# A change to a kernel

A Trainium2 kernel in raw Bass for eight cores. Each change is traced through the code before it is run; then its result is given, and at the end why.

## The inputs

The reference program's inputs, by name, type and shape, before any split over the cores:

~~~text
x: float32 [2, 512, 512]
ctx_2048: float32 [2, 1024, 512]
pos_BxS2: int32 [2, 1024]
itok_BxS_4096_4607: int32 [2, 512]
L0_xattn_Wq: float32 [2048, 512]
L0_xattn_Wk: float32 [512, 512]
L0_xattn_Wv: float32 [512, 512]
L0_xattn_Wo: float32 [512, 2048]
L0_xattn_q_norm_w: float32 [128]
L0_xattn_k_norm_w: float32 [128]
L0_ffn_gate_w: float32 [8, 512]
L0_ffn_w1: float32 [8, 352, 512]
L0_ffn_w2: float32 [8, 512, 352]
L0_ffn_w3: float32 [8, 352, 512]
L0_ffn_sw1: float32 [352, 512]
L0_ffn_sw2: float32 [512, 352]
L0_ffn_sw3: float32 [352, 512]
L0_ffn_expert_bias: float32 [8]
~~~

## The kernel

This version passes the check below. Parts that the changes do not touch are left out, as marked.

~~~python
from contextlib import ExitStack
import numpy as np
from concourse import mybir
F32, F32R, BF16, I32 = mybir.dt.float32, mybir.dt.float32r, mybir.dt.bfloat16, mybir.dt.int32
ACT, ALU, AX = mybir.ActivationFunctionType, mybir.AluOpType, mybir.AxisListType
CORES = 8
P = 128
B, S, D = 2, 512, 512
CTX = 1024
H, KVH, HD = 16, 4, 128
REP = H // KVH
DC = D // P
XB, CB = S // P, CTX // P
KT = XB + CB
# ... lines 15 to 21 left out
E, TOP_K, F = 8, 2, 352
NF = -(-F // P)
FP = NF * P
# ... lines 25 to 29 left out
SLOT = {i: (2 if i in (OWN, LAST) else i % 2 if i < OWN else (i - 1) % 2) for i in range(KT)}
# ... lines 31 to 41 left out
FIRST_MAXIMA = [((0, 4), (h, h + 1)) for h in range(REP)] + [((4, 8), (h, h + 1)) for h in range(REP)] + [
    (tiles, heads) for tiles in ((8, 10), (10, KT)) for heads in ((0, 2), (2, 4))]
NMAX = KC * REP
assert len(FIRST_MAXIMA) == NMAX
X_FREE = 8
MAXIMA_IN = (2, 2, 1, 2, 0, 1, 2, 2)
MAXIMA = {kt: tuple(range(sum(MAXIMA_IN[:kt]), sum(MAXIMA_IN[:kt + 1]))) for kt in range(KT)}
STEPS = KVH * KT
RING = 3
ANGLE_PARTS = (slice(0, 2), slice(2, 6), slice(6, KT))
# ... lines 52 to 58 stand in the diff
    left, parts = 2 * np.pi, []
    for _ in range(3):
        e = np.floor(np.log2(left)) - 7
        part = np.floor(left / 2.0 ** e) * 2.0 ** e
        parts.append(float(part))
        left -= part
# ... lines 65 to 74 left out
    g, kt = divmod(s, KT)
    return (KT - 1) * g + max(kt, 1)
def build(nc, x, ctxt, pos, wk, wv, wq, wo, normw, inv_freq, ident, wexp, sw13, sw2, gate, expert_bias, before, out):
    with ExitStack() as top:
        def sem(name):
            return top.enter_context(nc.semaphore(name))
        def sb(name, shape, dt=F32):
            return top.enter_context(nc.sbuf_tensor(name, shape, dt))
        def overlaid(name, shape):
            with nc.sbuf_tensor(name + "_plain", shape, F32) as plain:
                pass
            with nc.sbuf_tensor(name + "_16", shape[:-1] + [2 * shape[-1]], BF16) as short:
                pass
            return plain, sb(name, shape, F32R), short
        KV_G = 4 * KEYS
        kv_plain, kv, kv_16 = overlaid("kv", [P, KVH, KV_G])
# ... lines 91 to 93 left out
        xres = sb("xres", [P, D])
        idt = sb("idt", [P, P])
        ones = sb("ones", [P, P])
        minus = sb("minus", [P, P], F32R)
        gatew = sb("gatew", [P, DC, E])
        ebias = sb("ebias", [P, E])
        earlier = sb("earlier", [P, E, E])
        mhalf = sb("mhalf", [P, REP])
        posi = sb("posi", [P, KT], I32)
        posf = sb("posf", [P, KT])
        invf = sb("invf", [P, HALF])
        stats = sb("stats", [P, XB + len(HALVES), 6])
        mv = sb("mv", [P, XB + 1, 2])
        vare = sb("vare", [P, XB + 1])
        rstd = sb("rstd", [P, XB + 1])
        ss = sb("ss", [P, 2, REP])
        sse = sb("sse", [P, 2, REP])
# ... lines 111 to 121 stand in the diff
        WORK = 22912
        work_plain, work, work_16 = overlaid("work", [P, WORK])
        def part(at, n, dt=F32):
            if dt == BF16:
                return work_16[:, 2 * at:2 * (at + n)]
            return (work if dt == F32R else work_plain)[:, at:at + n]
        W = DC * 512
        wkv = part(0, 4 * W, F32R).rearrange("p (k j c d) -> p k j c d", k=2, j=2, c=DC)
        wqs = part(4 * W, 2 * W, F32R).rearrange("p (j c d) -> p j c d", j=2, c=DC)
        at = 6 * W
        st = part(at, 3 * 2 * D, F32R).rearrange("p (s j c k) -> p s j c k", s=3, j=2, c=DC)
        at += 6 * D
        kn = part(at, 2 * 512).rearrange("p (j d) -> p j d", j=2)
# ... lines 135 to 148 left out
        xring = part(at, 2 * D).rearrange("p (j d) -> p j d", j=2)
        at += 2 * D
        assert at <= WORK
        ang, turns = [q_plain[:, g, :, :].rearrange("p j k -> p (j k)")[:, 0:KT * HALF]
                      .rearrange("p (t d) -> p t d", t=KT) for g in (2, 1)]
        craw = q_plain[:, KVH - 1, :, :].rearrange("p j (c k) -> p j c k", c=DC)
        wraw = [kv_plain[:, :, k * KEYS + CB * P:(k + 1) * KEYS] for k in (2, 3)]
        at = 0
        p = part(at, RING * 512).rearrange("p (j k) -> p j k", j=RING)
        at += RING * 512
        ph = part(at, RING * 512, F32R).rearrange("p (j k) -> p j k", j=RING)
        at += RING * 512
# ... lines 161 to 167 stand in the diff
        at += 1024
        acc = part(at, 2 * 512).rearrange("p (j k) -> p j k", j=2)
        hs_split = part(at, 2 * FP, F32R).rearrange("p (j k) -> p j k", j=2)
# ... lines 171 to 185 stand in the diff
        EXPERT_AFTER = [-1, -1] + [(2 * W_OUT + (e + 1) * W_EXP // 2 - 1) // KV_G for e in range(E - 2)]
        sws, sw_low = [part(at, 2 * DC * FP, dt).rearrange("p (k c f) -> p k c f", k=2, c=DC) for dt in (F32, F32R)]
        sw_high = q[:, :, :, :].rearrange("p g j k -> p (g j k)")[:, 0:2 * DC * FP]\
            .rearrange("p (k c f) -> p k c f", k=2, c=DC)
        assert 2 * DC * FP <= (KVH - 1) * 2 * REP * P
# ... lines 191 to 198 stand in the diff
        at += D
        xt = part(at, D).rearrange("p (c k) -> p c k", c=DC)
        at += D
        diag_w = part(at, E * P).rearrange("p (e k) -> p e k", e=E)
        at += E * P
        sil = part(at, 2 * FP).rearrange("p (j k) -> p j k", j=2)
        at += 2 * FP
        hs = part(at, FP)
        at += FP
        xe = part(at, D, BF16).rearrange("p (j c k) -> p j c k", j=2, c=DC)
# ... lines 209 to 214 stand in the diff
        ps_s, ps_acc, ps_o, ps_gr, ps_m = [banks[:, j] for j in range(RING)], banks[:, 3], banks[:, 4], banks[:, 5], \
            [banks[:, j] for j in (6, 7)]
        ps_sums = [ps_gr] * (KVH - 1) + [ps_acc]
        ps_1, ps_3 = [banks[:, j] for j in (0, 2)], [banks[:, j] for j in (1, 6)]
        ps_y, ps_xt, ps_gate, ps_wb = banks[:, 4], [banks[:, j] for j in (5, 3)], banks[:, 6], \
            [banks[:, j] for j in (7, 3)]
        ps_h, ps_last = banks[:, 5], [banks[:, j] for j in (5, 3)]
        const_loaded, nw_loaded, small_loaded = sem("const_loaded"), sem("nw_loaded"), sem("small_loaded")
        idt_loaded = sem("idt_loaded")
        wk_loaded = [sem(f"wk_loaded{c}") for c in range(DC)]
        wv_loaded = [sem(f"wv_loaded{c}") for c in range(DC)]
        wq_loaded = [sem(f"wq_loaded{j}") for j in range(2)]
        c_loaded = [sem(f"c_loaded{j}") for j in range(2)]
        x_loaded = [sem(f"x_loaded{j}") for j in range(XB)]
        wo_loaded = [sem(f"wo_loaded{j}") for j in range(2)]
        sw_loaded = sem("sw_loaded")
        expert_loaded = [sem(f"expert_loaded{e}") for e in range(E)]
        stored = sem("stored")
        pos_f, ang_step, half_ready, sin_ready, sin_squared, cos_ready = (
            sem("pos_f"), sem("ang_step"), sem("half_ready"), sem("sin_ready"), sem("sin_squared"), sem("cos_ready"))
        made, nw_rot, tabs_done = sem("made"), sem("nw_rot"), sem("tabs_done")
        w_high, w_low, st_high, st_low = sem("w_high"), sem("w_low"), sem("st_high"), sem("st_low")
        wv_low = [sem(f"wv_low{j}") for j in range(2)]
        wq_low = [sem(f"wq_low{j}") for j in range(2)]
        stat_done, mv_done, vare_done, rstd_done = sem("stat_done"), sem("mv_done"), sem("vare_done"), sem("rstd_done")
        xn_done, x_turned = sem("xn_done"), sem("x_turned")
        unit_mm, v_mm = sem("unit_mm"), sem("v_mm")
        kn_copied, squared, rms_eps, rms_done = sem("kn_copied"), sem("squared"), sem("rms_eps"), sem("rms_done")
        direct_done, rot_done = sem("direct_done"), sem("rot_done")
        unit_turned, k_high, k_low, v_high, v_low = (
# ... lines 245 to 259 stand in the diff
        xe_done, up_mm, silu_done, h_done, down_mm, y_added = (
            sem("xe_done"), sem("up_mm"), sem("silu_done"), sem("h_done"), sem("down_mm"), sem("y_added"))
        def per_head(ap):
            return ap.rearrange("p (h d) -> p h d", d=HD)
        def tile_of(kind, i):
            if kind == "k":
                cols = slice(i * P, (i + 1) * P)
                return kh[:, :, cols], kl[:, :, cols]
            return per_head(q[:, i, 0]), per_head(q[:, i, 1])
        def diagonal(eng, dst, values, n):
# ... lines 270 to 286 stand in the diff
            return ps_p[PROJ.index((kind, i)) % len(ps_p)]
        def table(kind, i):
            return tabs[:, 2 if kind == "q" else i % 2]
        def tables_made(kind, i):
            return OWN + 2 if kind == "q" else i + 1 + (i > OWN)
        with nc.Block() as block:
            @block.sync
            def _(sp):
                def load_c(j):
                    if j >= 2:
                        sp.wait_ge(st_low, C_TILES[j - 2] + 1)
                    sp.dma_start(craw[:, j % 2], ctxt[j]).then_inc(c_loaded[j % 2], 16)
                def load_wq(g):
                    if g < 2:
                        for done, pieces in ((w_low, DC),) if g == 0 else ((wv_low[0], DC // 2), (wv_low[1], DC // 2)):
                            sp.wait_ge(done, pieces)
                    else:
                        for done in wq_low:
                            sp.wait_ge(done, DC // 2 * (g - 1))
                    sp.dma_start(wraw[g % 2], wq[g]).then_inc(wq_loaded[g % 2], 16)
                load_c(0)
                for c in range(DC):
                    sp.dma_start(wraw[0][:, c], wk[:, c]).then_inc(wk_loaded[c], 16)
                sp.dma_start(posi[:, :], pos).then_inc(const_loaded, 16)
                sp.dma_start(invf[:, :], inv_freq).then_inc(const_loaded, 16)
                load_c(1)
                sp.dma_start(nw[:, :, 0, :], normw).then_inc(nw_loaded, 16)
                for c in range(DC):
                    sp.dma_start(wraw[1][:, c], wv[:, c]).then_inc(wv_loaded[c], 16)
                sp.dma_start(xres[:, :], x[:, 0]).then_inc(x_loaded[0], 16)
                sp.dma_start(idt[:, :], ident).then_inc(idt_loaded, 16)
# ... lines 318 to 320 left out
                sp.dma_start(xring[:, 1], x[:, 1]).then_inc(x_loaded[1], 16)
                load_wq(1)
                sp.dma_start(gatew[:, :, :], gate).then_inc(small_loaded, 16)
                sp.dma_start(ebias[:, :], expert_bias).then_inc(small_loaded, 16)
                sp.dma_start(earlier[:, :, :], before).then_inc(small_loaded, 16)
                load_c(4)
                sp.wait_ge(x_turned, 1)
                sp.dma_start(xring[:, 0], x[:, 2]).then_inc(x_loaded[2], 16)
# ... lines 329 to 333 left out
                sp.wait_ge(x_turned, 2)
                sp.dma_start(xring[:, 1], x[:, 3]).then_inc(x_loaded[3], 16)
                sp.wait_ge(v_mm, KT)
                for g in range(2):
                    sp.dma_start(wos[:, g], wo[g]).then_inc(wo_loaded[g], 16)
                sp.wait_ge(unit_turned, NU)
                sp.wait_ge(squared, REP * NU)
                sp.wait_ge(x_turned, XB)
# ... lines 342 to 348 stand in the diff
                    sp.dma_start(out[:, cols], xres[:, cols]).then_inc(stored, 16)
                sp.wait_ge(stored, 16 * len(HALVES))
            @block.tensor
            def _(pe):
                def project(kind, i, first=0, last=DC):
                    n = PROJ.index((kind, i))
# ... lines 355 to 366 left out
                    high, low = st[:, SLOT[tile], 0], st[:, SLOT[tile], 1]
# ... lines 368 to 376 left out
                    for c in range(first, last):
                        mm = pe.matmul(ps, low[:, c], weights[:, 0, c], start=False, stop=(c == DC - 1))
                    if last == DC:
                        mm.then_inc(v_mm if kind == "v" else unit_mm, 1)
                def first_keys():
                    ps, weights = bank("k", 0), wkv[:, 0]
                    high, low = st[:, SLOT[0], 0], st[:, SLOT[0], 1]
# ... lines 384 to 388 left out
                    for c in range(DC):
                        pe.matmul(ps, low[:, c], weights[:, 0, c], start=False, stop=False)
                        pe.wait_ge(w_low, c + 1)
                        mm = pe.matmul(ps, high[:, c], weights[:, 1, c], start=False, stop=(c == DC - 1))
                    mm.then_inc(unit_mm, 1)
                def turn(kind, i):
# ... lines 395 to 401 left out
                    for h in range(REP):
# ... lines 403 to 405 left out
                        mm = pe.matmul(ps_t[u % 2][:, cols], ks[:, u % 2, cols], idt[:, :], start=False, stop=True,
                                       is_transpose=True)
                    mm.then_inc(unit_turned, 1)
                def turn_x(m):
# ... lines 410 to 414 left out
                    for c in range(DC):
                        cols = slice(c * P, (c + 1) * P)
                        mm = pe.transpose(ps_x[:, cols], xring[:, m % 2, cols], idt[:, :])
                    mm.then_inc(x_turned, 1)
                def maxima(g, k):
# ... lines 420 to 427 left out
                    for h in range(*heads):
                        at = (h - heads[0]) * n
                        mm = pe.matmul(ps_m[max_bank(j)][:, at:at + n], q[:, g, 0, h * P:(h + 1) * P],
                                       kh[:, g, first * P:last * P], start=True, stop=True)
                    mm.then_inc(max_mm, 1)
# ... lines 433 to 448 left out
                def shift(s):
                    g = s // KT
                    pe.wait_ge(diagm_done, g + 1)
                    pe.matmul(ps_s[s % RING], minus[:, :], diagm[:, g % 2], start=False, stop=True).then_inc(s_mm, 1)
                def values(s):
                    g, kt = divmod(s, KT)
                    keys = slice(kt * P, (kt + 1) * P)
                    if kt == 0:
                        if g:
                            pe.wait_ge(o_copied, g)
                        else:
                            pe.wait_ge(v_low, KT - 1)
                    elif s == KT - 1:
                        pe.wait_ge(v_low, KT)
                    pe.wait_ge(ph_done, s + 1)
                    pe.matmul(ps_o, vh[:, g, keys], ph[:, s % RING], start=(kt == 0), stop=False)
                    pe.matmul(ps_o, vl[:, g, keys], ph[:, s % RING], start=False, stop=False)
                    pe.wait_ge(pl_done, s + 1)
                    pe.matmul(ps_o, vh[:, g, keys], pl[:, s % RING], start=False, stop=(kt == KT - 1)).then_inc(pv_mm, 1)
# ... lines 468 to 474 stand in the diff
                    mm.then_inc(sums_mm, 1)
                def last_sums():
                    pe.wait_ge(p_done, STEPS)
                    for h in range(REP):
                        cols = slice(h * P, (h + 1) * P)
# ... lines 480 to 499 stand in the diff
                    for h, cols, ps in LAST_OUT:
                        pe.wait_ge(o_copied, g + h + 1)
# ... lines 502 to 508 stand in the diff
                                  .broadcast_to([P, 4, P]), start=True, stop=True)
                pe.wait_ge(made, 3)
                idle(ps_p[-1], WARM_UP)
                first_keys()
                for step, *what in (
# ... lines 514 to 533 left out
                for s in range(STEPS):
# ... lines 535 to 538 left out
                    if g + 1 < KVH and s:
# ... lines 540 to 542 left out
                        last_sums()
                    values(s)
                    if s == STEPS - 3:
                        sums(g)
# ... lines 547 to 557 stand in the diff
                    pe.wait_ge(xn_done, XB + j + 1)
                    for c in range(j * DC // 2, (j + 1) * DC // 2):
                        at = c * P - HALVES[j].start
                        mm = pe.transpose(ps_xt[j][:, at:at + P], xn2[:, c * P:(c + 1) * P], idt[:, :])
                    mm.then_inc(xt_turned, 1)
                idle(ps_o, KEEP_WARM_COPY)
                pe.wait_ge(small_loaded, 48)
                for c in range(DC):
                    pe.wait_ge(xt_copied, c * len(HALVES) // DC + 1)
                    mm = pe.matmul(ps_gate[:, 0:E], xt[:, c], gatew[:, c], start=(c == 0), stop=(c == DC - 1))
                mm.then_inc(gated, 1)
                def up(r, weights, moving):
                    if r >= 2:
                        pe.wait_ge(h_done, r - 1)
                    for k in range(2):
                        ps = (ps_1, ps_3)[k][r % 2]
                        for f in range(NF):
                            cols = slice(f * P, (f + 1) * P)
                            for c in range(DC):
                                mm = pe.matmul(ps[:, cols], weights[:, k, c, cols], moving[:, c],
                                               start=(c == 0), stop=(c == DC - 1))
                    mm.then_inc(up_mm, 1)
                def shared_up(k, chunks):
                    pe.wait_ge(sw_low_done, SW_PIECES)
                    ps = (ps_1, ps_3)[k][0][:, 0:FP]
                    for c in chunks:
                        pe.wait_ge(xt_low_done, c * len(HALVES) // DC + 1)
                        pe.matmul(ps, xt_split[:, 0, c], sw_high[:, k, c], start=(c == 0), stop=False)
                        pe.matmul(ps, xt_split[:, 0, c], sw_low[:, k, c], start=False, stop=False)
                        mm = pe.matmul(ps, xt_split[:, 1, c], sw_high[:, k, c], start=False, stop=(c == DC - 1))
                    if (k, c) == (1, DC - 1):
                        mm.then_inc(up_mm, 1)
                def turn_hidden():
                    pe.wait_ge(h_done, 1)
                    for f in range(NF):
                        cols = slice(f * P, (f + 1) * P)
                        mm = pe.transpose(ps_h[:, cols], hs[:, cols], idt[:, :])
                    mm.then_inc(hs_turned, 1)
                def shared_down():
# ... lines 597 to 605 stand in the diff
                    last = r == E
                    for cols, ps in zip(HALVES, ps_last) if last else ((slice(0, D), ps_y),):
                        for f in range(NF):
                            mm = pe.matmul(ps[:, 0:cols.stop - cols.start], hidden[:, f * P:(f + 1) * P],
                                           weights[:, f, cols], start=(f == 0 and (r == 1 or last)),
                                           stop=(f == NF - 1 and last))
                        mm.then_inc(down_mm, 1)
                def expert_up(e):
                    pe.wait_ge(expert_loaded[e], 16)
                    pe.wait_ge(xe_done, e + 1)
                    up(1 + e, experts[e][:, 0:2 * DC * FP].rearrange("p (k c f) -> p k c f", k=2, c=DC), xe[:, e % 2])
# ... lines 617 to 635 left out
            def _(act):
                def copy(dst, src):
                    return act.activation(dst, src, ACT.Copy)
                def high(i):
                    if i == LAST:
                        act.wait_ge(unit_mm, UNIT["q", KVH - 1] + 1)
# ... lines 642 to 644 left out
                    if i in X_TILES:
                        act.wait_ge(x_turned, X_TILES.index(i) + 1)
# ... lines 647 to 651 left out
                    copy(st[:, SLOT[i], 0], src).then_inc(st_high, 1)
                def key_weights_high(c):
                    act.wait_ge(wk_loaded[c], 16)
                    copy(wkv[:, 0, 0, c], wraw[0][:, c]).then_inc(w_high, 1)
                def value_weights_high(c):
                    act.wait_ge(wv_loaded[c], 16)
                    copy(wkv[:, 1, 0, c], wraw[1][:, c]).then_inc(w_high, 1)
                def query_weights_high(g, c):
# ... lines 660 to 662 left out
                    copy(wqs[:, 0, c], wraw[g % 2][:, c]).then_inc(w_high, 1)
# ... lines 664 to 689 left out
                def value_high(i):
                    act.wait_ge(v_mm, i + 1)
                    if i == CB:
                        for done in wq_low:
                            act.wait_ge(done, DC // 2 * (KVH - 1))
                    copy(vh[:, :, i * P:(i + 1) * P], per_head(bank("v", i))).then_inc(v_high, 1)
                def turned_high(kind, i):
# ... lines 697 to 703 left out
                    copy(tile_of(kind, i)[0], per_head(ps_t[u % 2])).then_inc(k_high, 1)
# ... lines 705 to 731 left out
                ):
                    step(*what)
                act.wait_ge(made, 3)
                act.activation(warm[:, :], ones[:, 0:1], ACT.Exp)
                for s in range(STEPS):
                    g, kt = divmod(s, KT)
                    act.wait_ge(s_mm, s + 1)
                    if s >= RING:
                        act.wait_ge(pl_done, s - RING + 1)
                        act.wait_ge(acc_done, used_count(s - RING))
                    act.activation(p[:, s % RING], ps_s[s % RING], ACT.Exp, scale=SCALE).then_inc(p_done, 1)
# ... lines 743 to 771 stand in the diff
                for j in range(len(HALVES)):
                    act.wait_ge(xt_turned, j + 1)
                    copy(xt[:, j * DC // 2:(j + 1) * DC // 2], ps_xt[j][:, 0:D // 2].rearrange("p (c k) -> p c k", k=P))\
                        .then_inc(xt_copied, 1)
                for j in range(len(HALVES)):
                    copy(xt_split[:, 0, j * DC // 2:(j + 1) * DC // 2],
                         ps_xt[j][:, 0:D // 2].rearrange("p (c k) -> p c k", k=P)).then_inc(xt_high_done, 1)
                act.wait_ge(gated, 1)
                act.activation(score[:, :], ps_gate[:, 0:E], ACT.Sigmoid).then_inc(scored, 1)
                act.activation(warm[:, :], ones[:, 0:1], ACT.Silu)
                for r in range(1 + E):
# ... lines 783 to 785 left out
                    act.activation(sil[:, r % 2], ps_1[r % 2][:, 0:FP], ACT.Silu).then_inc(silu_done, 1)
                    if r == 3:
                        act.wait_ge(hs_turned, 1)
                        copy(hs_split[:, 0], ps_h[:, 0:FP]).then_inc(hs_high_done, 1)
            @block.gpsimd
            def _(pool):
                def rsqrt(m):
                    pool.wait_ge(mv_done, m + 1)
                    pool.tensor_scalar(vare[:, m:m + 1], mv[:, m, 1:2], LN_EPS, None, ALU.add).then_inc(vare_done, 1)
# ... lines 795 to 814 left out
                def rms(kind, i):
# ... lines 816 to 819 left out
                    pool.tensor_scalar(sse[:, u % 2], ss[:, u % 2], RMS_EPS, None, ALU.add).then_inc(rms_eps, 1)
# ... lines 821 to 842 left out
                pool.memset(ones[:, :], 1.0).then_inc(made, 1)
                pool.wait_ge(made, 2)
                pool.tensor_scalar(minus[:, :], ones[:, :], -1.0, None, ALU.mult).then_inc(made, 1)
                pool.wait_ge(nw_loaded, 16)
                pool.tensor_scalar(nw[:, :, 1, 0:HALF], nw[:, :, 0, HALF:HD], -1.0, None, ALU.mult).then_inc(nw_rot, 1)
# ... lines 848 to 863 left out
                ):
                    step(*what)
# ... lines 866 to 869 left out
                for e in range(E):
                    if EXPERT_AFTER[e] < 0:
                        load_expert(e)
                for s in range(STEPS):
                    g, kt = divmod(s, KT)
                    pool.wait_ge(ph_done, s + 1)
                    if s >= RING:
# ... lines 877 to 884 stand in the diff
                            if EXPERT_AFTER[e] == g - 1:
                                load_expert(e)
                rsqrt(XB)
            @block.vector
            def _(dve):
                def angles(k, first, last):
# ... lines 891 to 898 left out
                    for step in range(first, last):
                        if step or k:
                            dve.wait_ge(ang_step, ANGLE_STEPS * k + step)
                        if step == 0:
                            done = dve.tensor_tensor(
                                a, posf[:, tiles].rearrange("p (t a) -> p t a", a=1).broadcast_to(shape),
                                invf[:, :].rearrange("p (a d) -> p a d", a=1).broadcast_to(shape), ALU.mult)
                        elif step == 1:
                            done = dve.tensor_scalar(whole, a, 1 / (2 * np.pi), round_up, ALU.mult, ALU.add)
                        elif step == 2:
                            done = dve.tensor_scalar(whole, whole, round_up, None, ALU.subtract)
                        elif step < ANGLE_STEPS - 1:
                            done = dve.scalar_tensor_tensor(out=a, in0=whole, scalar=-two_pi_parts()[step - 3], in1=a,
                                                            op0=ALU.mult, op1=ALU.add)
                        else:
                            limit = float(np.float32(3.1415925))
                            done = dve.tensor_scalar(a, a, limit, -limit, ALU.min, ALU.max)
                        done.then_inc(ang_step, 1)
                def cosines(k):
                    tiles = ANGLE_PARTS[k]
                    dve.wait_ge(half_ready, k + 1)
                    dve.tensor_tensor(cos[:, tiles], turns[:, tiles], turns[:, tiles], ALU.mult).then_inc(sin_squared, 1)
                    dve.wait_ge(sin_squared, k + 1)
                    dve.tensor_scalar(cos[:, tiles], cos[:, tiles], -2.0, 1.0, ALU.mult, ALU.add).then_inc(cos_ready, 1)
                def low(i):
# ... lines 924 to 955 left out
                def rotate(kind, i):
# ... lines 957 to 962 left out
                    dve.tensor_tensor(per_head(ks[:, u % 2]).rearrange("p h (a d) -> p h a d", a=2), halves[:, :, ::-1, :],
                                      table(kind, i)[:, 1:2].rearrange("p h (a d) -> p h a d", a=2)
                                      .broadcast_to([P, REP, 2, HALF]), ALU.mult).then_inc(rot_done, 1)
                def value_low(i):
                    dve.wait_ge(v_high, i + 1)
                    if i == CB:
                        for done in wq_low:
                            dve.wait_ge(done, DC // 2 * KVH)
# ... lines 971 to 973 left out
                def turned_low(kind, i):
# ... lines 975 to 977 left out
                    dve.tensor_tensor(lower, per_head(ps_t[u % 2]), upper.bitcast(F32), ALU.subtract).then_inc(k_low, 1)
# ... lines 979 to 987 left out
                def shifts(g):
# ... lines 989 to 992 left out
                    if g >= 2:
                        dve.wait_ge(s_mm, KT * (g - 1))
# ... lines 995 to 998 left out
                for step, *what in (
# ... lines 1000 to 1013 left out
                    (turned_low, "k", 3), (turned_low, "q", 0), (rotate, "k", 5), (low, 8),
                    (value_low, 6), (rotate, "k", 6), (query_weights_low, 2, 0),
                    (query_weights_low, 2, 2), (maxima, 0, 0), (turned_low, "k", 4),
                    (rotate, "k", 7), (maxima, 0, 1), (low, 9), (value_low, 7),
                    (turned_low, "k", 5), (rotate, "q", 1), (maxima, 0, 2), (query_weights_low, 3, 0),
                    (turned_low, "k", 6), (maxima, 0, 3), (rotate, "k", 8), (low, 10),
                    (turned_low, "k", 7), (query_weights_low, 3, 2), (maxima, 0, 4),
                    (rotate, "q", 2), (value_low, 8), (turned_low, "q", 1), (turned_low, "k", 8), (maxima, 0, 5),
                    (rotate, "k", 9), (low, 11), (rotate, "q", 3),
                    (turned_low, "q", 2), (maxima, 0, 6), (rotate, "k", 10), (turned_low, "k", 9),
                    (value_low, 9), (maxima, 0, 7), (rotate, "k", 11), (turned_low, "q", 3),
                    (value_low, 10), (maxima, 0, 8), (turned_low, "k", 10), (maxima, 0, 9),
# ... lines 1026 to 1031 stand in the diff
                        dve.wait_ge(p_done, s + 1)
                        if s == 1:
                            dve.wait_ge(k_low, NU)
                        else:
                            dve.wait_ge(acc_done, (KT - 1) * g + kt - 1)
                        last = kt == KT - 1 or s == STEPS - 2
                        if last and g >= 2:
# ... lines 1039 to 1098 stand in the diff
                    .then_inc(mv_done, 1)
                for cols in HALVES:
                    dve.wait_ge(rstd_done, XB + 1)
                    dve.wait_ge(mv_done, XB + 1)
                    dve.tensor_scalar(xn2[:, cols], xres[:, cols], mv[:, XB, 0:1], rstd[:, XB:XB + 1],
                                      ALU.subtract, ALU.mult).then_inc(xn_done, 1)
                for j in range(len(HALVES)):
                    chunks = slice(j * DC // 2, (j + 1) * DC // 2)
                    dve.wait_ge(xt_high_done, j + 1)
                    dve.tensor_tensor(xt_split[:, 1, chunks], xt[:, chunks], xt_split[:, 0, chunks].bitcast(F32),
                                      ALU.subtract).then_inc(xt_low_done, 1)
                def rows(ap):
                    return ap.rearrange("p (a e) -> p a e", a=1).broadcast_to([P, E, E])
# ... lines 1112 to 1114 left out
                dve.tensor_tensor(pick[:, :], score[:, :], ebias[:, :], ALU.add).then_inc(picking, 1)
                dve.wait_ge(picking, 1)
                dve.tensor_tensor(tied[:, :, :], rows(pick[:, :]), cols(pick[:, :]), ALU.is_equal).then_inc(picking, 1)
                dve.tensor_tensor(above[:, :, :], rows(pick[:, :]), cols(pick[:, :]), ALU.is_gt).then_inc(picking, 1)
                dve.wait_ge(picking, 2)
                dve.tensor_tensor(tied[:, :, :], tied[:, :, :], earlier[:, :, :], ALU.mult).then_inc(picking, 1)
                dve.wait_ge(picking, 4)
                dve.tensor_tensor(above[:, :, :], above[:, :, :], tied[:, :, :], ALU.add).then_inc(picking, 1)
                dve.wait_ge(picking, 5)
                dve.tensor_reduce(rank[:, :], above[:, :, :], AX.X, ALU.add).then_inc(picking, 1)
                dve.wait_ge(picking, 6)
                dve.scalar_tensor_tensor(out=weight[:, :], in0=rank[:, :], scalar=float(TOP_K), in1=score[:, :],
                                         op0=ALU.is_lt, op1=ALU.mult).then_inc(weighed, 1)
                dve.wait_ge(weighed, 1)
                for j in range(2):
                    diagonal(dve, diag_w[:, j * 4:j * 4 + 4], weight[:, j * 4:j * 4 + 4], 4).then_inc(diagw_done, 1)
# ... lines 1131 to 1137 left out
                def hidden(r, dst):
# ... lines 1139 to 1141 left out
                    dve.tensor_tensor(dst, sil[:, r % 2], ps_3[r % 2][:, 0:FP], ALU.mult).then_inc(h_done, 1)
# ... lines 1143 to 1153 left out
                dve.wait_ge(down_mm, E)
                dve.tensor_tensor(xres[:, :], xres[:, :], ps_y, ALU.add).then_inc(y_added, 1)
                dve.wait_ge(y_added, 1)
                for j, cols in enumerate(HALVES):
                    dve.wait_ge(down_mm, E + j + 1)
                    dve.tensor_tensor(xres[:, cols], xres[:, cols], ps_last[j][:, 0:D // 2], ALU.add).then_inc(y_added, 1)
def kernel(**inputs):
# ... lines 1161 to 1208 left out
    args = [nc.dram_tensor(f"in_{n}", maps[0][n].shape, mybir.dt.from_np(maps[0][n].dtype), kind="ExternalInput").ap()
            for n in names]
    args.append(nc.dram_tensor("out_0", (P, D), F32, kind="ExternalOutput").ap())
# ... lines 1212 to 1215 left out
~~~

## The check

Each version is built for the chip and then run in the instruction-level simulator with its race detector on. The run must end, and the outputs must be finite and agree with the reference within bounds. A version can fail by a data race, a semaphore race, a deadlock, NaN or inf, wrong values, a read of memory that it has not written, or a refusal by the build. The simulator fills memory that was never written with NaN and refuses most reads of bytes that still belong to an earlier tile.

## Change 1, to the kernel above

~~~diff
--- before.py
+++ after.py
@@ -52,7 +52,14 @@
 WARM_UP = 9
 KEEP_WARM = 16
 KEEP_WARM_COPY = 2
-SW_PIECES, SW_STEPS = 2 * DC + NF, 6
+SW_PIECES = 2 * DC + NF
+SW_AT = {(1, 9): 0, (1, 10): 1, (1, 11): 8, (2, 9): 2, (2, 10): 3, (2, 11): 4,
+         (3, 1): 5, (3, 2): 6, (3, 3): 7, (3, 5): 9, (3, 7): 10}
+SW_ORDER = [SW_AT[at] for at in sorted(SW_AT)]
+SW_AFTER = {n: -(-(n + 1) * FP // (2 * REP * P)) if n < 2 * DC else 0 for n in range(SW_PIECES)}
+assert sorted(SW_ORDER) == list(range(SW_PIECES))
+assert all(g >= SW_AFTER[n] for (g, kt), n in SW_AT.items())
+OUT_AT = 3
 HALVES = tuple(slice(j * D // 2, (j + 1) * D // 2) for j in range(2))
 LAST_OUT = tuple((h, slice(0, D), h) for h in range(REP - 1)) + ((REP - 1, HALVES[0], 6), (REP - 1, HALVES[1], 3))
 def two_pi_parts():
@@ -111,11 +118,9 @@
         rr = sb("rr", [P, 2, REP])
         mx = sb("mx", [P, 2, REP, KC + 1])
         mtop = sb("mtop", [P, 2, REP])
-        inv = sb("inv", [P, REP])
+        inv = sb("inv", [P, 2, REP])
         score = sb("score", [P, E])
         pick = sb("pick", [P, E])
-        above = sb("above", [P, E, E])
-        tied = sb("tied", [P, E, E])
         rank = sb("rank", [P, E])
         weight = sb("weight", [P, E])
         warm = sb("warm", [P, 1])
@@ -161,7 +166,6 @@
         pl = part(at, RING * 512, F32R).rearrange("p (j k) -> p j k", j=RING)
         at += RING * 512
         wos = part(at, 2 * REP * D).rearrange("p (j h d) -> p j h d", j=2, h=REP)
-        sw2_high = part(at, NF * D, F32R).rearrange("p (f d) -> p f d", f=NF)
         at += 2 * REP * D
         diagm = part(at, 2 * 512, F32R).rearrange("p (j k) -> p j k", j=2)
         xt_split = diagm.rearrange("p j (c k) -> p j c k", c=DC)
@@ -171,15 +175,12 @@
         at += 1024
         oraw = part(at, 512)
         at += 512
-        on, on_low = part(at, 512), part(at, 512, F32R)
-        at += 512
-        diag_inv = part(at, 512)
-        at += 512
+        sw2_high = [part(at + f * D, D, F32R) for f in range(2)]
+        at += 2 * D
         assert at == 6 * W
         assert at + W_EXP == A_EXPERT_END
         kv_places = kv_16[:, :, :].rearrange("p g k -> p (g k)")
         W_OUT = REP * D
-        wo_split = kv[:, 0, 0:2 * W_OUT].rearrange("p (j h d) -> p j h d", j=2, h=REP)
         experts = [part(at + e * W_EXP // 2, W_EXP // 2, BF16) for e in range(2)] + [
             kv_places[:, 4 * W_OUT + e * W_EXP:4 * W_OUT + (e + 1) * W_EXP] for e in range(E - 2)]
         at += W_EXP
@@ -191,8 +192,8 @@
         at += 2 * DC * FP
         sw2s, sw2_low = [part(at, NF * D, dt).rearrange("p (f d) -> p f d", f=NF) for dt in (F32, F32R)]
         at += NF * D
-        on_high = part(at, REP * P, F32R)
-        at += REP * P
+        sw2_high.append(part(at, D, F32R))
+        at += D
         assert at <= WORK
         at = 0
         xn2 = part(at, D)
@@ -209,6 +210,8 @@
         at += D
         hb = part(at, FP, BF16).rearrange("p (j k) -> p j k", j=2)
         at += FP
+        above, tied = [part(at + a * E * E, E * E).rearrange("p (a b) -> p a b", a=E) for a in range(2)]
+        at += 2 * E * E
         assert at <= 3 * RING * 512
         banks = top.enter_context(nc.psum_tensor("banks", [P, 8, 512], F32))
         ps_p, ps_t, ps_x = [banks[:, j] for j in (0, 1, 4, 5)], [banks[:, j] for j in (2, 3)], banks[:, 6]
@@ -245,15 +248,12 @@
             sem("unit_turned"), sem("k_high"), sem("k_low"), sem("v_high"), sem("v_low"))
         max_mm, max_done, max_joined, diagm_done = sem("max_mm"), sem("max_done"), sem("max_joined"), sem("diagm_done")
         s_mm, p_done, ph_done, pl_done, pv_mm = sem("s_mm"), sem("p_done"), sem("ph_done"), sem("pl_done"), sem("pv_mm")
-        acc_done, sums_mm, inv_done, diag_done, spread_mm = (
-            sem("acc_done"), sem("sums_mm"), sem("inv_done"), sem("diag_done"), sem("spread_mm"))
+        acc_done, sums_mm, inv_done = sem("acc_done"), sem("sums_mm"), sem("inv_done")
         part_sums = sem("part_sums")
         sw_high_done, sw_low_done = sem("sw_high_done"), sem("sw_low_done")
         xt_high_done, xt_low_done = sem("xt_high_done"), sem("xt_low_done")
         hs_turned, hs_high_done, hs_low_done = sem("hs_turned"), sem("hs_high_done"), sem("hs_low_done")
-        wo_high_done, wo_low_done = sem("wo_high_done"), sem("wo_low_done")
-        on_high_done, on_low_done = sem("on_high_done"), sem("on_low_done")
-        o_copied, on_done, wo_mm = sem("o_copied"), sem("on_done"), sem("wo_mm")
+        o_copied, out_mm = sem("o_copied"), sem("out_mm")
         x_added, xt_turned, xt_copied, gated, scored = (
             sem("x_added"), sem("xt_turned"), sem("xt_copied"), sem("gated"), sem("scored"))
         picking, weighed, diagw_done, wb_mm = sem("picking"), sem("weighed"), sem("diagw_done"), sem("wb_mm")
@@ -270,17 +270,11 @@
             return eng.tensor_tensor(
                 dst, idt[:, :].rearrange("p (h k) -> p h k", h=1).broadcast_to([P, n, P]),
                 values.rearrange("p (h k) -> p h k", k=1).broadcast_to([P, n, P]), ALU.mult)
-        def out_weights_low(eng, g, h):
-            eng.wait_ge(wo_high_done, REP * g + h + 1)
-            eng.tensor_tensor(wo_split[:, 1, h], wos[:, g % 2, h], wo_split[:, 0, h].bitcast(F32), ALU.subtract)\
-                .then_inc(wo_low_done, 1)
         def sw_piece(n):
             if n < 2 * DC:
                 return tuple(w[:, n // DC, n % DC] for w in (sws, sw_high, sw_low))
-            return tuple(w[:, n - 2 * DC] for w in (sw2s, sw2_high, sw2_low))
-        def sw_pieces(kt):
-            step, per_step = kt - (KT - SW_STEPS), -(-SW_PIECES // SW_STEPS)
-            return range(step * per_step, min((step + 1) * per_step, SW_PIECES))
+            n -= 2 * DC
+            return sw2s[:, n], sw2_high[n], sw2_low[:, n]
         def sums_of(ps):
             return ps.rearrange("p (h k) -> p h k", k=P)[:, :, 0:1].rearrange("p h a -> p (h a)")
         def bank(kind, i):
@@ -342,7 +336,7 @@
                 sp.dma_start(sws[:, :, :, :], sw13).then_inc(sw_loaded, 16)
                 sp.dma_start(sw2s[:, :, :], sw2).then_inc(sw_loaded, 16)
                 for g in range(2, KVH):
-                    sp.wait_ge(wo_low_done, REP * (g - 1))
+                    sp.wait_ge(out_mm, REP * (g - 1))
                     sp.dma_start(wos[:, g % 2], wo[g]).then_inc(wo_loaded[g % 2], 16)
                 for j, cols in enumerate(HALVES):
                     sp.wait_ge(y_added, j + 2)
@@ -468,7 +462,7 @@
                 def sums(g):
                     pe.wait_ge(acc_done, (KT - 1) * (g + 1) - (g == KVH - 1))
                     if 0 < g < KVH - 1:
-                        pe.wait_ge(x_added, g)
+                        pe.wait_ge(x_added, REP * g)
                     for h in range(REP):
                         cols = slice(h * P, (h + 1) * P)
                         mm = pe.matmul(ps_sums[g][:, cols], acc[:, g % 2, cols], ones[:, :], start=True, stop=True)
@@ -480,20 +474,14 @@
                         mm = pe.matmul(ps_m[1][:, cols], p[:, (STEPS - 1) % RING, cols], ones[:, :],
                                        start=True, stop=True)
                     mm.then_inc(sums_mm, 1)
-                def spread(g):
-                    pe.wait_ge(diag_done, g + 1)
-                    pe.matmul(ps_gr, ones[:, :], diag_inv, start=True, stop=True).then_inc(spread_mm, 1)
-                def project_out(g, heads=range(REP)):
-                    pe.wait_ge(on_low_done, g + 1)
-                    pe.wait_ge(on_done, len(HALVES) * (g + 1))
-                    pe.wait_ge(wo_low_done, REP * (g + 1))
-                    for h in heads:
-                        cols = slice(h * P, (h + 1) * P)
-                        pe.matmul(ps_gr, on_high[:, cols], wo_split[:, 0, h], start=(h == 0), stop=False)
-                        pe.matmul(ps_gr, on_high[:, cols], wo_split[:, 1, h], start=False, stop=False)
-                        mm = pe.matmul(ps_gr, on_low[:, cols], wo_split[:, 0, h], start=False, stop=(h == REP - 1))
-                    if h == REP - 1:
-                        mm.then_inc(wo_mm, 1)
+                def project_out(g, h):
+                    pe.wait_ge(wo_loaded[g % 2], 16 * (g // 2 + 1))
+                    pe.wait_ge(o_copied, g + 1)
+                    pe.wait_ge(inv_done, g + 1)
+                    if g or h:
+                        pe.wait_ge(x_added, REP * g + h)
+                    pe.matmul(ps_gr, oraw[:, h * P:(h + 1) * P], wos[:, g % 2, h], start=True, stop=True)\
+                        .then_inc(out_mm, 1)
                 def project_out_last():
                     g = KVH - 1
                     pe.wait_ge(wo_loaded[g % 2], 16 * (g // 2 + 1))
@@ -502,7 +490,7 @@
                         if cols == HALVES[-1]:
                             pe.wait_ge(inv_done, KVH)
                         pe.matmul(banks[:, ps, 0:cols.stop - cols.start], oraw[:, h * P:(h + 1) * P],
-                                  wos[:, g % 2, h, cols], start=True, stop=True).then_inc(wo_mm, 1)
+                                  wos[:, g % 2, h, cols], start=True, stop=True).then_inc(out_mm, 1)
                 def idle(ps, count):
                     for _ in range(count):
                         pe.matmul(ps, minus[:, :], minus[:, :].rearrange("p (a k) -> p a k", a=1)
@@ -547,11 +535,9 @@
                     if g:
                         if kt == 1:
                             sums(g - 1)
-                        elif kt == 3:
-                            spread(g - 1)
-                        elif kt == 7:
-                            project_out(g - 1, range(REP if g < KVH - 1 else REP - 1))
-                project_out(KVH - 2, (REP - 1,))
+                        elif OUT_AT <= kt < OUT_AT + REP - (g == KVH - 1):
+                            project_out(g - 1, kt - OUT_AT)
+                project_out(KVH - 2, REP - 1)
                 project_out_last()
                 idle(ps_o, KEEP_WARM)
                 for j in range(len(HALVES)):
@@ -597,9 +583,9 @@
                     pe.wait_ge(hs_low_done, 1)
                     for f in range(NF):
                         cols = slice(f * P, (f + 1) * P)
-                        pe.matmul(ps_y, hs_split[:, 0, cols], sw2_high[:, f], start=False, stop=False)
+                        pe.matmul(ps_y, hs_split[:, 0, cols], sw2_high[f], start=False, stop=False)
                         pe.matmul(ps_y, hs_split[:, 0, cols], sw2_low[:, f], start=False, stop=False)
-                        mm = pe.matmul(ps_y, hs_split[:, 1, cols], sw2_high[:, f], start=False, stop=(f == NF - 1))
+                        mm = pe.matmul(ps_y, hs_split[:, 1, cols], sw2_high[f], start=False, stop=(f == NF - 1))
                     mm.then_inc(down_mm, 1)
                 def down(r, hidden, weights):
                     pe.wait_ge(h_done, r + 1)
@@ -743,29 +729,17 @@
                     if s >= RING:
                         act.wait_ge(pv_mm, s - RING + 1)
                     act.activation(ph[:, s % RING], ps_s[s % RING], ACT.Exp, scale=SCALE).then_inc(ph_done, 1)
-                    if g and 1 <= kt <= REP:
-                        act.wait_ge(wo_loaded[(g - 1) % 2], 16 * ((g - 1) // 2 + 1))
-                        if g == 1:
-                            act.wait_ge(pv_mm, KT)
-                        else:
-                            act.wait_ge(wo_mm, g - 1)
-                        copy(wo_split[:, 0, kt - 1], wos[:, (g - 1) % 2, kt - 1]).then_inc(wo_high_done, 1)
-                    if g == KVH - 1 and kt >= KT - SW_STEPS:
-                        act.wait_ge(s_mm, KT * g)
-                        act.wait_ge(wo_low_done, REP * g)
+                    if (g, kt) in SW_AT:
+                        n = SW_AT[g, kt]
+                        if SW_AFTER[n]:
+                            act.wait_ge(s_mm, KT * SW_AFTER[n])
                         act.wait_ge(sw_loaded, 32)
-                        for n in sw_pieces(kt):
-                            copy(sw_piece(n)[1], sw_piece(n)[0]).then_inc(sw_high_done, 1)
-                    if g and kt == 5:
-                        act.wait_ge(on_done, len(HALVES) * g)
-                        if g > 1:
-                            act.wait_ge(wo_mm, g - 1)
-                        copy(on_high, on).then_inc(on_high_done, 1)
+                        copy(sw_piece(n)[1], sw_piece(n)[0]).then_inc(sw_high_done, 1)
                     if (g and kt == 0) or s == STEPS - 1:
                         done = g if kt == 0 else KVH
                         act.wait_ge(pv_mm, KT * done)
                         if done > 1:
-                            act.wait_ge(on_done, len(HALVES) * (done - 1))
+                            act.wait_ge(out_mm, REP * (done - 1))
                         for cols in (slice(0, D),) if s < STEPS - 1 else [slice(h * P, (h + 1) * P) for h in range(REP)]:
                             copy(oraw[:, cols], ps_o[:, cols]).then_inc(o_copied, 1)
                 act.activation(warm[:, :], ones[:, 0:1], ACT.Sigmoid)
@@ -877,8 +851,6 @@
                         pool.wait_ge(pv_mm, s - RING + 1)
                     pool.tensor_tensor(pl[:, s % RING], p[:, s % RING], ph[:, s % RING].bitcast(F32), ALU.subtract)\
                         .then_inc(pl_done, 1)
-                    if 1 <= g < KVH - 1 and 1 <= kt <= REP:
-                        out_weights_low(pool, g - 1, kt - 1)
                     if g and kt == 1:
                         pool.wait_ge(pv_mm, KT * g)
                         for e in range(E):
@@ -1026,6 +998,13 @@
                     (maxima, 0, 10), (maxima, 0, 11), (shifts, 0), (turned_low, "k", 11), (value_low, 11),
                 ):
                     step(*what)
+                def add_head(g, h):
+                    dve.wait_ge(out_mm, REP * g + h + 1)
+                    dve.wait_ge(inv_done, g + 1)
+                    if g or h:
+                        dve.wait_ge(x_added, REP * g + h)
+                    dve.scalar_tensor_tensor(out=xres[:, :], in0=ps_gr, scalar=inv[:, g % 2, h:h + 1], in1=xres[:, :],
+                                             op0=ALU.mult, op1=ALU.add).then_inc(x_added, 1)
                 for s in range(STEPS):
                     g, kt = divmod(s, KT)
                     if 1 <= kt and s < STEPS - 1:
@@ -1039,60 +1018,39 @@
                             dve.wait_ge(sums_mm, g - 1)
                         dve.tensor_tensor(acc[:, g % 2] if last else ps_acc, p[:, (s - 1) % RING] if kt == 1 else ps_acc,
                                           p[:, s % RING], ALU.add).then_inc(acc_done, 1)
+                    if g and OUT_AT < kt <= OUT_AT + REP - (g == KVH - 1):
+                        add_head(g - 1, kt - OUT_AT - 1)
                     if g + 1 < KVH:
                         for k in MAXIMA[kt]:
                             maxima(g + 1, k)
                         if kt == 8:
                             shifts(g + 1)
-                    if g == KVH - 1 and 1 <= kt <= REP:
-                        out_weights_low(dve, g - 1, kt - 1)
-                    if g == KVH - 1 and kt >= KT - SW_STEPS:
-                        for n in sw_pieces(kt):
-                            plain, high, low = sw_piece(n)
-                            dve.wait_ge(sw_high_done, n + 1)
-                            dve.tensor_tensor(low, plain, high.bitcast(F32), ALU.subtract).then_inc(sw_low_done, 1)
-                    if g and kt == 5:
-                        dve.wait_ge(on_high_done, g)
-                        dve.wait_ge(on_done, len(HALVES) * g)
-                        dve.tensor_tensor(on_low, on, on_high.bitcast(F32), ALU.subtract).then_inc(on_low_done, 1)
+                    if (g, kt) in SW_AT:
+                        n = SW_AT[g, kt]
+                        plain, high, low = sw_piece(n)
+                        dve.wait_ge(sw_high_done, SW_ORDER.index(n) + 1)
+                        dve.tensor_tensor(low, plain, high.bitcast(F32), ALU.subtract).then_inc(sw_low_done, 1)
                     if s == STEPS - 1:
                         dve.wait_ge(sums_mm, KVH)
-                        dve.tensor_copy(inv[:, :], sums_of(ps_sums[g])).then_inc(part_sums, 1)
-                        dve.wait_ge(wo_mm, KVH - 1)
-                        dve.wait_ge(x_added, KVH - 2)
-                        dve.tensor_tensor(xres[:, :], xres[:, :], ps_gr, ALU.add).then_inc(x_added, 1)
+                        dve.tensor_copy(inv[:, g % 2], sums_of(ps_sums[g])).then_inc(part_sums, 1)
+                        add_head(g - 1, REP - 1)
                         dve.wait_ge(part_sums, 1)
                         dve.wait_ge(sums_mm, KVH + 1)
-                        dve.tensor_tensor(inv[:, :], inv[:, :], sums_of(ps_m[1]), ALU.add).then_inc(part_sums, 1)
+                        dve.tensor_tensor(inv[:, g % 2], inv[:, g % 2], sums_of(ps_m[1]), ALU.add).then_inc(part_sums, 1)
                         dve.wait_ge(part_sums, 2)
-                        dve.reciprocal(inv[:, :], inv[:, :]).then_inc(inv_done, 1)
+                        dve.reciprocal(inv[:, g % 2], inv[:, g % 2]).then_inc(inv_done, 1)
                     if g and kt == 2:
                         dve.wait_ge(sums_mm, g)
-                        dve.reciprocal(inv[:, :], sums_of(ps_gr)).then_inc(inv_done, 1)
-                        dve.wait_ge(inv_done, g)
-                        diagonal(dve, diag_inv.rearrange("p (h k) -> p h k", h=REP), inv[:, :], REP)\
-                            .then_inc(diag_done, 1)
-                    if g and kt == 4:
-                        dve.wait_ge(spread_mm, g)
-                        dve.wait_ge(o_copied, g)
-                        if g > 1:
-                            dve.wait_ge(wo_mm, g - 1)
-                        for cols in HALVES:
-                            dve.tensor_tensor(on[:, cols], oraw[:, cols], ps_gr[:, cols], ALU.mult).then_inc(on_done, 1)
-                    if 0 < g < KVH - 1 and kt == 9:
-                        dve.wait_ge(wo_mm, g)
-                        if g > 1:
-                            dve.wait_ge(x_added, g - 1)
-                        dve.tensor_tensor(xres[:, :], xres[:, :], ps_gr, ALU.add).then_inc(x_added, 1)
+                        dve.reciprocal(inv[:, (g - 1) % 2], sums_of(ps_gr)).then_inc(inv_done, 1)
                 dve.wait_ge(inv_done, KVH)
                 for n, (h, cols, ps) in enumerate(LAST_OUT):
-                    dve.wait_ge(wo_mm, KVH + n)
-                    dve.wait_ge(x_added, KVH - 2 + (n + 1 if n < REP else REP))
+                    dve.wait_ge(out_mm, REP * (KVH - 1) + n + 1)
+                    dve.wait_ge(x_added, REP * (KVH - 1) + min(n, REP - 1))
                     dve.scalar_tensor_tensor(out=xres[:, cols], in0=banks[:, ps, 0:cols.stop - cols.start],
-                                             scalar=inv[:, h:h + 1], in1=xres[:, cols], op0=ALU.mult, op1=ALU.add)\
+                                             scalar=inv[:, (KVH - 1) % 2, h:h + 1], in1=xres[:, cols], op0=ALU.mult, op1=ALU.add)\
                         .then_inc(x_added, 1)
                 for j, cols in enumerate(HALVES):
-                    dve.wait_ge(x_added, KVH - 2 + REP + j + 1)
+                    dve.wait_ge(x_added, REP * KVH + j)
                     dve.bn_stats(stats[:, XB + j, :], xres[:, cols]).then_inc(stat_done, 1)
                 dve.wait_ge(stat_done, XB + len(HALVES))
                 dve.bn_aggr(mv[:, XB, :], stats[:, XB:XB + len(HALVES), :].rearrange("p a k -> p (a k)"))\
~~~

### Trace

1. The diff, in order.
- Constants: `SW_AT`, `SW_ORDER`, `SW_AFTER` and `OUT_AT` replace `SW_STEPS`.
- `inv` becomes `[P, 2, REP]`; `above` and `tied` move into `work`.
- `on`, `on_low`, `diag_inv`, `on_high` and `wo_split` go; `sw2_high` becomes a list of three slices.
- Semaphores: the wo, on, diag and spread ones go; `out_mm` replaces `wo_mm`.
- sync: the `wos` reload waits on `out_mm`.
- tensor: `sums` waits on `REP * g`; `project_out(g, h)` is one matmul per head into bank 5; `spread` goes.
- scalar: copies one shared-weight piece per listed step; the `oraw` guard is now `out_mm`.
- gpsimd: `out_weights_low` goes.
- vector: `add_head`, new piece order, new `inv` slots, new `x_added` counts.

2. Space. F=352 gives NF=3, FP=384, W=2048. The ring parts take 4608, `wos` ends at 8704, `diagm` at 9728, `acc` at 10752, `oraw` at 11264, and two `sw2_high` slices at 12288 = 6*W, so that assert holds. The third slice takes 512 words, exactly what `on_high` took, so the `WORK` bound is unchanged. In the later overlay: 512+512+1024+768+384+512+384 = 4096, plus 128 for `above` and `tied` = 4224 <= 4608. Standalone SBUF shrinks.

3. Do the constants agree? `SW_PIECES` = 8+3 = 11, and the eleven values of `SW_AT` cover 0 to 10 once. Sorted by step the order is 0,1,8,2,3,4,5,6,7,9,10. `SW_AFTER` is ceil((n+1)*384/1024): 1,1,2,2,2,3,3,3 for n=0..7, and 0 for the rest. Pieces 0 and 1 run in group 1, pieces 2 to 4 in group 2, 5 to 7 in group 3. Both asserts hold.

4. Does an early copy into `sw_high` destroy live `q`? Each group holds 1024 words. Piece 1 covers 384..768, group 0; piece 2 covers 768..1152, groups 0 and 1; piece 5 covers 1920..2304, groups 1 and 2. The copies wait `s_mm` 12, 24 and 36. `s_mm` is attached to `shift`, the last printed score matmul of a step, and matmuls complete in program order according to the Trainium skill on TensorE, so every score of the overwritten groups, and their earlier maxima, has finished. Closed by `act.wait_ge(s_mm, KT * SW_AFTER[n])`.

5. The other piece addresses: `sw2_high[0]` and `[1]` lie at 11264..12288, old `wqs` space. ACT writes the first at (1,11), after waiting `s_mm` 24, which no PE projection follows. The third slice is written at (3,7), in the space that held `on_high`. `sws` is read after `sw_loaded` 32. Vector's in-place low part waits `SW_ORDER.index(n) + 1`: piece 8 at (1,11) waits 3, and it is ACT's third copy; piece 10 waits 11. All increments come from ACT in that order. `shared_up` waits `sw_low_done` 11, which also precedes `sw2_high[f]` in `shared_down`.

6. Bank 5, first group. At (1,1) `sums(0)` writes it; at (1,2) vector reads it into `inv[:, 0]` and `inv_done` becomes 1. `project_out(0, 0)` at (1,3) waits `inv_done` 1, so that read is over. `add_head(0, 0)` at (1,4) waits `out_mm` 1. `project_out(0, 1)` at (1,4) waits `x_added` 1, and so on to head 3 at (1,6), read at (1,7): `x_added` 4. At (2,1) `sums(1)` waits `x_added` 4. Writer and reader of the bank alternate strictly.

7. Middle and end. `project_out(1, 0)` waits `inv_done` 2 and `x_added` 4. In group 3, heads 0 to 2 of group 2 run at kt 3..5 and are added at 4..6, reaching `x_added` 11. Head 3 is issued after the loop, waiting 11, and gives `out_mm` 12; the final step's `add_head(2, 3)` waits exactly 12 and 11. The later transpose into bank 5 depends on the normalised residual.

8. Could the final step deadlock? ACT waits `pv_mm` 48, then `out_mm` 12. PE reaches `project_out(2, 3)` after `values(47)`; its needs are `wo_loaded[0]` 32, `o_copied` 3, `inv_done` 3 and `x_added` 11, none of which needs ACT's final copies. Then ACT issues four copies, 4 to 7, which `project_out_last` waits for one by one. `inv_done` 4 needs `sums_mm` 5 from `last_sums`, printed before `values` in its step. No cycle.

9. Could the steady loop deadlock? PE at kt=4 needs the add that vector performs at kt=4 before `MAXIMA[4]`. Vector has only passed maxima up to kt=3, the same one-step lag that old `spread` at kt=3 had against `diag_done` at kt=2. The PE lines issuing maxima are left out, but the distance does not tighten. Vector's new wait at (1,9) needs ACT's step 21, which needs `s_mm` 22, `pv_mm` 19, `sw_loaded` 32, and older `pl` and `acc` counts, all behind. At (3,2) ACT's piece comes before the reciprocal and needs nothing from `project_out(2, 0)`.

10. `inv` slots. Group 0 uses slot 0, group 1 slot 1, group 2 slot 0, group 3 slot 1. The (3,2) rewrite of slot 0 follows `sums_mm` 3, whose `sums(2)` waited `x_added` 8, beyond the four reads. Slot 1's rewrite follows `sums_mm` 4, issued later still on PE, so group 1's reads are over. The late `add_head(2, 3)` reads slot 0 while slot 1 is filled.

11. `oraw` and `wos`. The (2,0) copy waits `out_mm` 4 and (3,0) waits 8, so the old matmuls have read `oraw`; `project_out(g)` waits `o_copied` g+1. `wos[:, 0]` reloads after `out_mm` 4 and is read at `wo_loaded[0]` 32; slot 1 after 8. The same counts cover both.

12. Residual chain. Each `add_head` waits the number of adds before it. `LAST_OUT` waits 12,13,14,15,15; the last two entries touch different halves. The total is 17, and `bn_stats` waits 16 and 17: 16 means head 3's first half has landed.

13. Values and operands. `oraw` holds dimension by query, so the matmul puts queries on partitions, where `sums_of` puts its sums; scaling by `inv[:, g % 2, h:h + 1]` after projection is equal to scaling before. The operands are plain fp32 on both sides, one bank of 512 columns, `start=True` each time, so no stale partial sum. `scalar_tensor_tensor` has one PSUM tensor and one SBUF tensor, within the one-PSUM-input limit that the Trainium skill states for VectorE.

14. `above` and `tied` at 4096..4224 overlay `pl[:, 2]`. They are written after `score`, which follows `gated` on PE, behind the last `values`; both are written before they are read.

15. Nothing printed fails. Users of removed names in left-out lines cannot be checked. The riskiest new access is the early overwrite of `q`, closed by the `s_mm` wait; next comes bank 5, closed by `x_added`. The forecast is a pass.

Verdict before the run: it passes the check (chance of passing: 88 in 100).

### Result

The version passed the check. It also gave the right result on a Trainium2 chip.

## Why change 1 passed

A near version read memory that it had not written, or went out of bounds:

~~~text
RuntimeError: Attempt to read data for sbuf tensor work (id: 40) accessed memory that's potentially conflicting with
  - work_plain (line 90, 
~~~

From that version to this one (the hunks that bear on the fault; 4 others are left out):

~~~diff
--- before.py
+++ after.py
@@ -269,8 +273,7 @@
         def sw_piece(n):
             if n < 2 * DC:
-                high, low = (w[:, n // DC, n % DC] for w in (sw_high, sw_low))
-            else:
-                high, low = (w[:, n - 2 * DC] for w in (sw2_high, sw2_low))
-            return low.bitcast(F32), high, low
+                return tuple(w[:, n // DC, n % DC] for w in (sws, sw_high, sw_low))
+            n -= 2 * DC
+            return sw2s[:, n], sw2_high[n], sw2_low[:, n]
         def sums_of(ps):
             return ps.rearrange("p (h k) -> p h k", k=P)[:, :, 0:1].rearrange("p h a -> p (h a)")
@@ -729,5 +732,6 @@
                     if (g, kt) in SW_AT:
                         n = SW_AT[g, kt]
-                        act.wait_ge(pv_mm, KT * SW_AFTER[n])
+                        if SW_AFTER[n]:
+                            act.wait_ge(s_mm, KT * SW_AFTER[n])
                         act.wait_ge(sw_loaded, 32)
                         copy(sw_piece(n)[1], sw_piece(n)[0]).then_inc(sw_high_done, 1)
@@ -1025,5 +1029,5 @@
                         n = SW_AT[g, kt]
                         plain, high, low = sw_piece(n)
-                        dve.wait_ge(sw_high_done, n + 1)
+                        dve.wait_ge(sw_high_done, SW_ORDER.index(n) + 1)
                         dve.tensor_tensor(low, plain, high.bitcast(F32), ALU.subtract).then_inc(sw_low_done, 1)
                     if s == STEPS - 1:
~~~

The easiest place to break was which name the shared-weight bytes are read under. `sws` and `sw_low`, like `sw2s` and `sw2_low`, are built at the same `at`: the first through `work_plain`, the second through `work`. The loads `sp.dma_start(sws[:, :, :, :], sw13)` and `sp.dma_start(sw2s[:, :, :], sw2)` write under the plain name.

The passing version uses `return tuple(w[:, n // DC, n % DC] for w in (sws, sw_high, sw_low))` and `return sw2s[:, n], sw2_high[n], sw2_low[:, n]`. The scalar copy and the vector subtraction therefore read the loaded weights under the name that was written. Of `work` they read only `sw2_high`, which the scalar copy has by then written under that name.

The near version returned `low.bitcast(F32), high, low`. Its first user, `copy(sw_piece(n)[1], sw_piece(n)[0])` (the vector subtraction waits for it on `sw_high_done`), read the weights through `work`, although the loads had written them under `work_plain`. The message says exactly this: a read of `work` conflicting with `work_plain`. Where the near `sw_high` and `sw2_high` lay is not printed. The rule comes from the message: the simulator tracks the overlaid names as separate tensors. The bytes had been loaded, so harm on a chip from this read alone is unlikely, but not run.

`sw_high` lay over `q` before the change too; copying into it in earlier steps is safe through `act.wait_ge(s_mm, KT * SW_AFTER[n])`.

The trace in hindsight. The forecast was right. Steps 4 and 5 carry it, but step 5 recorded only that "`sws` is read after `sw_loaded` 32" and did not compare the written and read names, the point on which the near version failed.

Step 9 is false in "the same one-step lag" and "the distance does not tighten". Old `spread` at PE kt=3 needed `diag_done` from vector kt=2; new `project_out(0, 1)` at PE kt=4 needs the add at vector kt=4, the same step. That add needs `out_mm` 1 from PE kt=3, so these printed lines form no cycle.

Step 9 rested on left-out maxima lines, step 8 on the left-out condition before `last_sums()`, step 5 on left-out projections. The pass settles these doubts for the simulator.

To carry over. When a change alters which overlaid name a piece is read through, check that the same name was written, by the load or an engine, before the first read, even where address and semaphore are right.
